# A change to a kernel

A Trainium2 kernel in raw Bass. Each change is traced through the code before it is run; then its result is given, and at the end why.

## The inputs

From the reference program:

~~~python
kernel_name = 'mk_adaln_d1_jaxref_r4_884b7f'
~~~

The reference program's inputs, by name, type and shape:

~~~text
L0_attn_x: float32 [2, 1024, 512]
L0_attn_Wq: float32 [512, 2048]
L0_attn_Wk: float32 [512, 512]
L0_attn_Wv: float32 [512, 512]
L0_attn_Wo: float32 [2048, 512]
L0_ffn_w_gate_up: float32 [4096, 512]
L0_ffn_w_proj: float32 [512, 2048]
L0_c: float32 [2, 512]
L0_wmod: float32 [512, 3072]
~~~

## The kernel

This version passes the check below. Parts that the changes do not touch are left out, as marked.

~~~python
from contextlib import ExitStack
import concourse.bass as bass
import numpy as np
from concourse import mybir
ALU = mybir.AluOpType
ACT = mybir.ActivationFunctionType
AX = mybir.AxisListType
F32 = mybir.dt.float32
F32R = mybir.dt.float32r
BF16 = mybir.dt.bfloat16
P = 128
B, S, E = 2, 1024, 512
T = B * S
H, KVH, D = 32, 8, 64
GQ = H // KVH
HID = 4 * E
QG = 64
CT = E // P
NCH = T // 512
ST = S // P
NEG = -1.0e30
LN_EPS = 1e-5
# ... lines 23 to 33 left out
class Chain:
    def __init__(self, eng, sem, base=0):
        self.eng, self.sem, self.base, self.n = eng, sem, base, 0
    def done(self, ins):
        self.n += 1
        return ins.then_inc(self.sem, 1)
    def wait(self):
        self.eng.wait_ge(self.sem, self.base + self.n)
    def step(self, ins):
        self.done(ins)
        self.wait()
def rsqrt_steps(link, dve, act_sqrt, var, tmp, out):
    act_sqrt()
    link(dve.reciprocal(out, tmp))
    link(dve.tensor_tensor(tmp, out, out, ALU.mult))
    link(dve.tensor_tensor(tmp, tmp, var, ALU.mult))
    link(dve.tensor_scalar(tmp, tmp, -0.5, 1.5, ALU.mult, ALU.add))
    link(dve.tensor_tensor(out, out, tmp, ALU.mult))
def prologue(nc, x, c, wmod, ident_in, gates_dram, ident, modT, hT_hi, hT_lo, prefetch):
    with ExitStack() as ctx:
        sb = lambda n, s, d: ctx.enter_context(nc.sbuf_tensor(n, s, d))
        sem = lambda n: ctx.enter_context(nc.semaphore(n))
# ... lines 56 to 62 left out
        xn = sb("xn", [P, 2, 4, E], F32)
        bst = sb("bst", [P, 4, 6], F32)
        mv = sb("mv", [P, 4, 2], F32)
        var = sb("var", [P, 4], F32)
        tmp = sb("tmp", [P, 4], F32)
        rstd = sb("rstd", [P, 4], F32)
        h32 = sb("h32", [P, CT, 512], F32)
# ... lines 70 to 73 left out
        x_in = [sem("a_x_in0"), sem("a_x_in1")]
# ... lines 75 to 80 left out
        link_dve, var_ready, sqrt_done = sem("a_link"), sem("a_var"), sem("a_sqrt")
        xn_ready, tr_done, h_ready, split_done = sem("a_xn"), sem("a_tr"), sem("a_h"), sem("a_split")
# ... lines 83 to 132 left out
        def _(dve):
            chain = Chain(dve, link_dve)
            def statistics(n):
                dve.wait_ge(x_in[n % 2], 16 * (n // 2 + 1))
                for t in range(4):
                    chain.done(dve.bn_stats(bst[:, t, :], xt[:, n % 2, t, :]))
                chain.wait()
                for t in range(4):
                    chain.done(dve.bn_aggr(mv[:, t, :], bst[:, t, :]))
                chain.wait()
                dve.tensor_scalar(var[:], mv[:, :, 1], LN_EPS, None, ALU.add).then_inc(var_ready, 1)
            def normalise(n):
                def root():
                    dve.wait_ge(sqrt_done, n + 1)
                rsqrt_steps(chain.step, dve, root, var[:], tmp[:], rstd[:])
                if n >= 2:
                    dve.wait_ge(tr_done, CT * (n - 1))
                for t in range(4):
                    i = dve.tensor_scalar(xn[:, n % 2, t, :], xt[:, n % 2, t, :], mv[:, t, 0:1], rstd[:, t:t + 1],
                                          ALU.subtract, ALU.mult)
                i.then_inc(xn_ready, 1)
            def split(n):
                cols = slice(512 * n, 512 * n + 512)
                for k in range(CT):
                    dve.wait_ge(h_ready, CT * n + k + 1)
                    dve.tensor_tensor(hT_lo[:, k, cols], h32[:, k, :], hT_hi[:, k, cols].bitcast(F32),
                                      ALU.subtract).then_inc(split_done, 1)
            def mod_vectors(layer):
                m = ps[:, MOD_BANK, 0:2 * CT * B].rearrange("p (v k b) -> p v k b", v=2, k=CT)
                dve.wait_ge(mod_done, layer + 1)
                dve.tensor_copy(modT[:, 2 * layer], m[:, 0]).then_inc(modT_done, 1)
                dve.tensor_scalar(modT[:, 2 * layer + 1], m[:, 1], 1.0, None, ALU.add).then_inc(modT_done, 1)
# ... lines 165 to 186 left out
            dve.scalar_tensor_tensor(out=graw[:], in0=graw[:], scalar=0.25, in1=gsgn[:], op0=ALU.max,
                                     op1=ALU.mult).then_inc(gates_done, 1)
        @block.tensor
        def _(pe):
            def transposes(n):
                pe.wait_ge(xn_ready, n + 1)
                for k in range(CT):
# ... lines 194 to 197 left out
                    i.then_inc(tr_done, 1)
# ... lines 199 to 215 left out
            pe.transpose(ps[:, C_BANK, 0:B * CT], cs_rows[:], ident[0:B * CT, 0:B * CT]).then_inc(c_turned, 1)
# ... lines 217 to 231 left out
PAIRS = 8
# ... lines 233 to 235 left out
ROWS = [(0, 0), (0, 1), (0, 2), (0, 3), (1, 0), (1, 1), (1, 2), (1, 3)]
# ... lines 237 to 239 left out
RB = PAIRS * len(ROWS)
ROWS_BEFORE = 8
X_USES = [("kv", 1, 1, 1), ("v", 1, 0, 7), ("qx", 1, 0, 9), ("qx", 1, 1, 14), ("qy", 1, 0, 19), ("qy", 1, 1, 24),
# ... lines 243 to 245 left out
LAST_ROW = {("qx", 0): 39, ("qy", 0): 55, ("qx", 1): 7, ("qy", 1): 23}
X_BODY = len(X_USES)
DEN_COLS = 32
UNITS, UNIT_STEPS = 6, 12
# ... lines 250 to 256 stand in the diff
        self.upto = [sum(amounts[:n + 1]) for n in range(len(amounts))]
        self.early = self.per - sum(amounts[:here]) if here is not None else 0
    def await_(self, eng, g, n):
        n, more = n % len(self.upto), n // len(self.upto)
        value = g * self.per + (self.upto[n] + self.early + more * self.per)
        if not (isinstance(value, int) and value <= 0):
            eng.wait_ge(self.sem, value)
WN = GQ * D + 2 * D
def load_weights(sp, wq, wk, wv, w_raw, w_in, g):
    for w, at, n in ((wq, 0, GQ * D), (wk, GQ * D, D), (wv, GQ * D + D, D)):
# ... lines 267 to 273 stand in the diff
        w_hi = sb("w_hi", [P, CT, WN], F32R)
        w_lo = sb("w_lo", [P, CT, WN], F32R)
        ident_r = sb("ident_r", [P, P], F32R)
# ... lines 277 to 281 left out
        k_hh = sb("k_hh", [P, B, S], F32R)
        k_l0 = sb("k_l0", [P, B, S], F32R)
        v_hl = sb("v_hl", [P, B, ST, P], F32R)
# ... lines 285 to 291 stand in the diff
        den = sb("den", [P, 2, len(ROWS)], F32)
        rd = sb("rd_b", [P, 2, DEN_COLS], F32)
        rd_turned = sb("rd_turned", [P, 2, DEN_COLS], F32)
# ... lines 295 to 301 left out
        ps = ctx.enter_context(nc.psum_tensor("ps_b", [P, 8, 512], F32))
        consts_ready, pads_ready, k_scaled, whi_ready, w_ready = [sem(n) for n in (
            "consts_ready", "pads_ready", "k_scaled", "whi_ready", "w_ready")]
# ... lines 305 to 311 stand in the diff
            "swapped", "rotated", "qhi_ready", "qlo_ready", "q_placed")]
        rd_ready, rd_flipped, rd_out = [sem(n) for n in ("rd_ready", "rd_flipped", "rd_out")]
        rd_in = [sem("rd_in%d" % i) for i in range(2)]
        wf_in, abs_ready, sign_ready, gsum_ready, gscale_ready, above_ready, picked, hat_ready, dif_ready, mag_ready, tern_ready, tern_out = [
            sem("t_" + n) for n in ("in", "abs", "sign", "gsum", "gscale", "above", "picked", "hat", "dif", "mag", "tern", "out")]
        block = ctx.enter_context(nc.Block())
# ... lines 318 to 321 left out
        blocks_o, blocks_a, blocks_s = [Events(s, [1] * (2 * PAIRS), None) for s in (o_copied, o_added, o_scaled)]
        blocks_shift, blocks_rd, blocks_out = [[Events(s, [16] * PAIRS, None) for s in pair] for pair in (o_shifted, rd_in, o_out)]
# ... lines 324 to 340 left out
        pairs_rd, pairs_flip = [Events(s, [1] * PAIRS, None) for s in (rd_ready, rd_flipped)]
        pairs_out = Events(rd_out, [64] * PAIRS, None)
# ... lines 343 to 349 left out
        class Body:
            def __init__(self, g, low, high):
                self.g, self.low, self.high = g, low, high
            def holds(self, back, first, last):
                return first <= self.low - back and self.high - back <= last
            def rows(self, T, delay):
# ... lines 356 to 433 left out
        def _(sp):
            ot_g = ot_dram.rearrange("(g h d) t -> g d h t", g=KVH, h=GQ)
            def store(g, n):
# ... lines 437 to 439 left out
                to = ot_g[bass.ds(g, 1), :, :, cols].rearrange("g d h t -> (g d) h t")
                blocks_s.await_(sp, g, n)
                sp.dma_start(to, o_sb[0:D, n % 2, :].rearrange("d (h t) -> d h t", h=GQ)).then_inc(o_out[n % 2], 16)
# ... lines 443 to 456 left out
            def save_den(g, n):
                pairs_flip.await_(sp, g, n)
                for b in range(P // DEN_COLS):
                    rows = slice(DEN_COLS * b, DEN_COLS * b + DEN_COLS)
                    sp.dma_start(rden_dram[n % 2, :, rows], rd_turned[rows.start:rows.start + len(ROWS), n % 2, :]).then_inc(rd_out, 16)
            def spread_den(g, n):
                if n % 2 == 0:
                    pairs_out.await_(sp, g, n // 2)
                row = rden_dram[n // 2 % 2, GQ * (n % 2):GQ * (n % 2) + GQ, :].rearrange("(o h) q -> o (h q)", o=1)
                blocks_s.await_(sp, g, n - 2)
                sp.dma_start(rd_all[:, n % 2, :], row.broadcast_to([D, GQ * P])).then_inc(rd_in[n % 2], 16)
            def step(body, T):
# ... lines 469 to 473 left out
                    save_den(g, n)
                for k in range(2):
                    for g, n in body.pairs(T, 5 + 2 * k):
# ... lines 477 to 488 stand in the diff
            pe.wait_ge(consts_ready, 2)
            pe.wait_ge(pads_ready, 2)
            def await_x(g, n):
# ... lines 492 to 514 left out
            def turn_values(g, n):
                for t in range(ST):
                    i = pe.transpose(ps[:, X_BANK, t * D:(t + 1) * D], rot_c[D:P, t // 4, t % 4 * P:t % 4 * P + P],
                                     ident[D:P, D:P])
# ... lines 519 to 542 left out
            def turn(g, T):
                unit, parity, i, j, column, block_ = tile_of(T)
# ... lines 545 to 551 left out
            def values(g, T):
                unit, parity, i, j, column, block_ = tile_of(T)
# ... lines 554 to 562 left out
            def step(body, T):
# ... lines 564 to 577 left out
        def _(act):
# ... lines 579 to 581 left out
            act.copy(ident_r[:], ident[:]).then_inc(consts_ready, 1)
# ... lines 583 to 585 left out
            def shift(g, n):
                blocks_o.await_(act, g, n)
                act.dma_start(o_low[:, n % 2, :], o_sb[D:P, n % 2, :]).then_inc(o_shifted[n % 2], 16)
# ... lines 589 to 596 left out
            def copy_out(g, n):
# ... lines 598 to 600 left out
                act.copy(o_sb[:, n % 2, :], ps[:, O_BANK, :]).then_inc(o_copied, 1)
            def exponentials(g, r):
                unit, parity, i, h, column, k = row_of(r)
# ... lines 604 to 606 left out
                act.activation(p_32[:, parity, h, column * P:column * P + nk], s, ACT.Exp, bias=negm[:, k:k + 1], scale=1.0,
                               accum_out=den[:, parity, k:k + 1]).then_inc(p_ready, 1)
            def step(body, T):
# ... lines 610 to 657 left out
        def _(dve):
            dve.wait_ge(consts_in, 48)
            dve.wait_ge(pads_ready, 2)
            def low(g, T):
                tiles_hi.await_(dve, g, T)
                dve.tensor_tensor(p_lo[:, T % P_RING, :], ps[:, T_BANK + T % 2, :], p_hi[:, T % P_RING, :].bitcast(F32),
                                  ALU.subtract).then_inc(plo_ready, 1)
# ... lines 665 to 670 left out
            def rotary_products(g, n):
# ... lines 672 to 674 left out
                rows = D if kind == "kv" else P
# ... lines 676 to 684 left out
                dve.tensor_tensor(out[1], src, by[1], ALU.mult).then_inc(x_used, 1)
            def step(body, T):
# ... lines 687 to 691 left out
                for g, n, _ in body.uses(T, 1, kinds=("v",)):
                    unit = X_USES[n][1]
                    v_high.await_(dve, g, V.index(n))
                    dve.tensor_tensor(v_hl[:, unit, :, D:P], ps[:, X_BANK, :].rearrange("p (t d) -> p t d", d=D),
                                      v_hl[:, unit, :, 0:D].bitcast(F32), ALU.subtract).then_inc(x_used, 1)
# ... lines 697 to 705 left out
                for g, u in body.units(T, 4):
                    units_abs.await_(dve, g, u)
                    dve.tensor_reduce(gsum[:], w_abs[:].rearrange("p (g e) -> p g e", e=QG), AX.X,
                                      ALU.add).then_inc(gsum_ready, 1)
                for g, u in body.units(T, 5):
                    units_sum.await_(dve, g, u)
                    dve.tensor_scalar(gscale[:], gsum[:], 1.0 / QG, 1e-8, ALU.mult, ALU.max).then_inc(gscale_ready, 1)
                for g, u in body.units(T, 6):
                    units_scale.await_(dve, g, u)
                    dve.tensor_scalar(above[:], gscale[:], ROUND_HALF, None, ALU.mult).then_inc(above_ready, 1)
                for g, u in body.units(T, 7):
                    units_above.await_(dve, g, u)
                    units_out.await_(dve, g, u - 1)
                    dve.tensor_tensor(w_hat[:].rearrange("p (g e) -> p g e", e=QG), w_abs[:].rearrange("p (g e) -> p g e", e=QG),
                                      above[:].unsqueeze(2).broadcast_to([P, NG, QG]), ALU.is_gt).then_inc(picked, 1)
                if body.split(T, W_LOW):
                    splits_hi.await_(dve, body.g, 0)
                    dve.tensor_tensor(w_lo[:], w_raw[:], w_hi[:].bitcast(F32), ALU.subtract).then_inc(w_ready, 1)
            bodies(dve, step)
        @block.gpsimd
        def _(pool):
# ... lines 727 to 729 left out
            def step(body, T):
                for g, n in body.blocks(T, LAG + 3):
                    blocks_shift[n % 2].await_(pool, g, n // 2)
                    pool.tensor_tensor(o_sb[0:D, n % 2, :], o_sb[0:D, n % 2, :], o_low[:, n % 2, :],
                                       ALU.add).then_inc(o_added, 1)
                for g, n in body.blocks(T, LAG + 4):
                    blocks_a.await_(pool, g, n)
                    blocks_rd[n % 2].await_(pool, g, n // 2)
                    pool.tensor_tensor(o_sb[0:D, n % 2, :], o_sb[0:D, n % 2, :], rd_all[:, n % 2, :], ALU.mult).then_inc(o_scaled, 1)
                for g, n, _ in body.uses(T, 6, kinds=("kv", "qx", "qy")):
                    rows, buf = D if X_USES[n][0] == "kv" else P, buf_of(n)
                    buf_swap[buf].await_(pool, g, BUF[buf].index(n))
                    pool.tensor_tensor(rot_c[0:rows, buf, :], rot_c[0:rows, buf, :], rot_x[0:rows, buf, :],
                                       ALU.add).then_inc(rotated[buf], 1)
                for g, n, _ in body.uses(T, 8, kinds=("kv",)):
                    _, unit, part, _ = X_USES[n]
                    kv_hi.await_(pool, g, KV.index(n))
                    pool.tensor_tensor(k_l0[0:D, unit, kv_cols(part)], rot_c[0:D, part, :],
                                       k_hh[0:D, unit, kv_cols(part)].bitcast(F32), ALU.subtract).then_inc(k_ready, 1)
                for g, n, _ in body.uses(T, 8, kinds=("qx", "qy")):
# ... lines 750 to 752 left out
                    pool.tensor_tensor(rot_x[:, buf, :].bitcast(F32R), rot_c[:, buf, :], rot_s[:, buf, :],
                                       ALU.subtract).then_inc(qlo_ready[buf], 1)
                for g, u in body.units(T, 8):
                    units_picked.await_(pool, g, u)
                    hat = w_hat[:].rearrange("p (g e) -> p g e", e=QG)
                    pool.tensor_tensor(hat, hat, gscale[:].unsqueeze(2).broadcast_to([P, NG, QG]), ALU.mult).then_inc(hat_ready, 1)
                for g, u in body.units(T, 9):
                    units_hat.await_(pool, g, u)
                    pool.tensor_tensor(w_hat[:], w_hat[:], w_abs[:], ALU.subtract).then_inc(dif_ready, 1)
                for g, u in body.units(T, 10):
                    units_dif.await_(pool, g, u)
                    pool.tensor_tensor(w_hat[:], w_abs[:], w_hat[:], ALU.add).then_inc(mag_ready, 1)
                for g, u in body.units(T, 11):
                    units_mag.await_(pool, g, u)
                    units_sign.await_(pool, g, u)
                    pool.tensor_tensor(w_hat[:], w_hat[:], w_sign[:], ALU.mult).then_inc(tern_ready, 1)
            bodies(pool, step)
KT = H * D // P
MT = HID // P
HALF = 256
HT = HALF // P
PIECE = 4
PH = KT // PIECE
NPC = 2 * PH
RING = 2
O_RING = 4
# ... lines 779 to 789 stand in the diff
        xt = sb("xt_c", [P, 2, HT, E], F32)
        x2 = sb("x2_c", [P, 2, HT, E], F32)
        free = sb("free", [P, 1], F32)
        w_tern = sb("w_tern_c", [P, 2, 1024], BF16)
        ident_b = sb("ident_b", [P, P], BF16)
        ps = ctx.enter_context(nc.psum_tensor("ps_c", [P, 2, HT, 512], F32))
# ... lines 796 to 803 stand in the diff
        def chunks(eng, body):
            body(0, True)
            with eng.Fori(1, NCH) as n:
# ... lines 807 to 816 stand in the diff
                i, p = divmod(s, PH)
                k = slice(p * PIECE, (p + 1) * PIECE)
                sp.dma_start(o_raw[:, s % O_RING], ot_n[bass.ds(n, 1), :, i, k].rearrange("n p k t -> (n p) k t")).then_inc(o_in[s % O_RING], 16)
            def body(n, first):
                for s in range(NPC):
                    i, p = divmod(s, PH)
                    if not (first and s < O_RING):
                        sp.wait_ge(olo_ready, n * NPC + (s + 1 - O_RING))
                    load_piece(n, s)
# ... lines 826 to 842 stand in the diff
                for s in range(NPC):
                    i, p = divmod(s, PH)
                    if first and i == 0:
# ... lines 846 to 849 left out
                    for t in range(HT):
                        for k in range(PIECE):
                            hi = o_hi[:, s % RING, k, t * P:(t + 1) * P]
                            lo = o_lo[:, s % RING, k, t * P:(t + 1) * P]
                            kk = p * PIECE + k
                            pe.matmul(ps[:, i, t, :], hi, wo_hi[:, kk, :], start=(kk == 0), stop=False)
                            pe.matmul(ps[:, i, t, :], hi, wo_lo[:, kk, :], start=False, stop=False)
# ... lines 857 to 860 left out
            def turn(n, first, unit):
                pe.wait_ge(tern_in[unit % 2], n * (16 * TERNS // 2) + 16 * (unit // 2 + 1))
# ... lines 863 to 870 left out
        def _(act):
            act.copy(ident_b[:], ident[:]).then_inc(id_ready, 1)
            gu_n = tern_gu.rearrange("(h n v r p) d -> n p h v r d", h=2, n=NCH, v=2, p=P)
            wp_n = tern_p.rearrange("(n p) (j h) -> n p j h", p=P, j=2)
            def load_tern(n, u):
                if u < GU_TERNS:
                    src = gu_n[bass.ds(n, 1), :, u // 2, u % 2].rearrange("n p r d -> (n p) r d")
                    dst = w_tern[:, u % 2].rearrange("p (r d) -> p r d", r=2)
                else:
                    src = wp_n[bass.ds(n, 1), :, u - GU_TERNS, :].rearrange("n p h -> (n p) h")
                    dst = w_tern[:, u % 2]
                act.dma_start(dst, src).then_inc(tern_in[u % 2], 16)
            def output_weights(i):
                act.wait_ge(wo_in[i % 2], 16 * (i // 2 + 1))
                act.copy(wo_hi[:, 2 * i:2 * i + 2, :], wo_raw[:, i % 2]).then_inc(wo_hi_ready, 1)
            def body(n, first):
                load_tern(n, 0)
                load_tern(n, 1)
                for s in range(NPC):
# ... lines 890 to 895 left out
                    act.copy(o_hi[:, s % RING], o_raw[:, s % O_RING]).then_inc(ohi_ready, 1)
# ... lines 897 to 903 left out
            x_n = x.rearrange("(n i t p) e -> n p i t e", n=NCH, i=2, p=P)
            def load_rows(n, first, i):
                if not first:
                    act.wait_ge(x2_ready, 2 * n + (i - 1))
                act.dma_start(ga[:, i], gates_dram[0, bass.ds(n, 1), :].broadcast_to([P, E])).then_inc(ga_in[i], 16)
                act.dma_start(xt[:, i], x_n[bass.ds(n, 1), :, i].rearrange("n p t e -> (n p) t e")).then_inc(x_in[i], 16)
            def copy_turned(n, unit):
                act.wait_ge(turned, n * TERNS + (unit + 1))
                if unit < GU_TERNS:
                    dst = gu_b.rearrange("p (n v r h c) -> p n v r h c", n=NCH, v=2, r=2, h=2)
                    dst = dst[:, bass.ds(n, 1), unit % 2, :, unit // 2].rearrange("p n r c -> p (n r) c")
                    src = ps_t[:, unit % 2, :].rearrange("p (r c) -> p r c", r=2)
                else:
                    j0 = (unit - GU_TERNS) * 8
                    dst = wp_b.rearrange("p (m n c) -> p n m c", m=MT, n=NCH)
                    dst = dst[:, bass.ds(n, 1), j0:j0 + 8, :].rearrange("p n m c -> p (n m) c")
# ... lines 920 to 925 stand in the diff
        @block.vector
        def _(dve):
            def output_weights(i):
                dve.wait_ge(wo_hi_ready, i + 1)
                dve.tensor_tensor(wo_lo[:, 2 * i:2 * i + 2, :], wo_raw[:, i % 2], wo_hi[:, 2 * i:2 * i + 2, :].bitcast(F32),
                                  ALU.subtract).then_inc(wo_ready, 1)
            def add_residual(n, first, i):
                n_ = n if i == 0 else n - 1
                dve.wait_ge(ga_in[i], 16 * (n_ + 1))
                dve.wait_ge(x_in[i], 16 * (n_ + 1))
                if not first:
                    dve.wait_ge(x2_out[i], 16 * (n_ + i))
                dve.wait_ge(piece_done, n_ * NPC + (i + 1) * PH)
                dve.tensor_tensor(x2[:, i], ps[:, i], ga[:, i].unsqueeze(1).broadcast_to([P, HT, E]), ALU.mult).then_inc(y_used, 1)
                dve.wait_ge(y_used, 2 * n_ + (i + 1))
                dve.tensor_tensor(x2[:, i], x2[:, i], xt[:, i], ALU.add).then_inc(x2_ready, 1)
            def body(n, first):
                for s in range(NPC):
# ... lines 944 to 947 left out
                    dve.tensor_tensor(o_lo[:, s % RING], o_raw[:, s % O_RING], o_hi[:, s % RING].bitcast(F32),
                                      ALU.subtract).then_inc(olo_ready, 1)
                    if s == PH:
                        add_residual(n, first, 0)
# ... lines 952 to 960 stand in the diff
        gu = gu_f.rearrange("p (m h k c) -> p m h k c", m=MT, h=2, k=CT)
        wp = wp_f.rearrange("p (m e) -> p m e", m=MT)
        gu_b = gu_bf.rearrange("p (m h k c) -> p m h k c", m=MT, h=2, k=CT)
# ... lines 964 to 971 stand in the diff
        a_32 = sb("a_32", [P, 2, 512], F32)
        a_hi = sb("a_hi", [P, 2, 512], F32R)
        a_lo = sb("a_lo", [P, 2, 512], F32R)
        sq = sb("sq", [P, 512], F32)
        ssq = sb("ssq", [P, 512], F32)
        gb = sb("gb", [P, E], F32)
        ones = sb("ones", [P, 1], F32)
        free = sb("free_d", [P, 1], F32)
# ... lines 980 to 1000 stand in the diff
            with eng.Fori(0, (NCH - 2) // 2) as i:
# ... lines 1002 to 1015 stand in the diff
                sp.wait_ge(out_ready, n)
                sp.dma_start(out_n[bass.ds(n - 1, 1)].rearrange("n p t e -> (n p) t e"), y[:]).then_inc(out_done, 16)
            def body(n, parity, first, last):
# ... lines 1019 to 1027 stand in the diff
        @block.tensor
        def _(pe):
            def down(n, first, m):
                if first:
                    pe.wait_ge(wp_ready, m + 1)
                pe.wait_ge(alo_ready, n * MT + (m + 1))
                for t in range(4):
# ... lines 1035 to 1037 left out
                    pe.matmul(ps[:, Y_BANK + t, :], a_hi[:, m % 2, cols], wp[:, m, :], start=(m == 0), stop=False)
                    i = pe.matmul(ps[:, Y_BANK + t, :], a_lo[:, m % 2, cols], wp[:, m, :], start=False, stop=(m == MT - 1))
                i.then_inc(used, 1)
            def turn_rows(n, free):
                pe.wait_ge(xn_ready, n + 1)
                for k in range(CT):
                    if free and k % 2 == 0:
                        pe.wait_ge(a_ready, (n - 1) * MT + (PREP_AT - 1 + k // 2))
                    for t in range(4):
                        i = pe.transpose(ps[:, G_BANK + k, t * P:(t + 1) * P], xn[:, t, k * P:(k + 1) * P], ident[:])
                i.then_inc(tr_done, 1)
# ... lines 1049 to 1054 left out
            def body(n, parity, first, last):
                for m in range(MT):
# ... lines 1057 to 1059 left out
                    if m in (PREP_AT, PREP_AT + 1) and not last:
                        pe.wait_ge(h32_ready, (n + 1) * CT + 2 * (m - PREP_AT + 1))
                    if first:
                        pe.wait_ge(gu_ready, m + 1)
# ... lines 1064 to 1067 left out
                    for half, ready in ((0, gate_ready), (1, up_ready)):
                        for k in range(CT):
                            if m == 0 and half == 0:
                                pe.wait_ge(h_ready, CT * n + (k + 1))
                            pe.matmul(ps[:, bank + half, :], gu[:, m, half, k, :], h_hi[:, parity, k, :], start=(k == 0), stop=False)
                            i = pe.matmul(ps[:, bank + half, :], gu[:, m, half, k, :], h_lo[:, parity, k, :], start=False, stop=(k == CT - 1))
# ... lines 1074 to 1082 left out
            sum_squares(NCH)
        def modulate(act, n):
            act.wait_ge(tr_done, n + 1)
            act.wait_ge(mod_picked, n + 1)
# ... lines 1087 to 1095 stand in the diff
                act.wait_ge(rms_ready, n)
                act.activation(tmp[:, 1], var[:, 1], ACT.Sqrt).then_inc(rms_sqrt, 1)
            def weights(m):
                if m == 0:
                    act.copy(gu_last[:], gu_b[:, MT - 1]).then_inc(gu_saved, 1)
                if m >= MT // 2:
                    act.wait_ge(gu_ready, m)
# ... lines 1103 to 1109 stand in the diff
            def body(n, parity, first, last):
                for m in range(MT):
# ... lines 1112 to 1118 stand in the diff
                        weights(m + 2)
                    act.wait_ge(gate_ready, n * MT + (m + 1))
                    if not (first and m < 2):
                        act.wait_ge(a_ready, n * MT + (m - 1))
# ... lines 1123 to 1128 left out
            rms_root(NCH)
        @block.gpsimd
        def _(pool):
            pool.memset(ones[:], 1.0).then_inc(one_ready, 1)
            pool.memset(free[:], 0.0).then_inc(out_done, 16)
            def body(n, parity, first, last):
                for m in range(MT):
                    pool.wait_ge(a_ready, n * MT + (m + 1))
                    if m == 0:
                        if not first:
                            pool.wait_ge(ssq_turned, n)
                        pool.tensor_tensor(ssq[:], a_32[:, 0, :], a_32[:, 0, :], ALU.mult).then_inc(ssq_ready, 1)
                    else:
                        pool.wait_ge(ssq_ready, n * MT + m)
                        pool.tensor_tensor(sq[:], a_32[:, m % 2, :], a_32[:, m % 2, :], ALU.mult).then_inc(sq_ready, 1)
                        pool.wait_ge(sq_ready, n * (MT - 1) + m)
                        pool.tensor_tensor(ssq[:], ssq[:], sq[:], ALU.add).then_inc(ssq_ready, 1)
# ... lines 1146 to 1171 stand in the diff
                dve.wait_ge(h_split, n * CT + (k + 1))
                dve.tensor_tensor(h_lo[:, parity, k, :], xn[:, k, :], h_hi[:, parity, k, :].bitcast(F32), ALU.subtract).then_inc(h_ready, 1)
            def finish(n, between):
                dve.wait_ge(ssq_turned, n)
                dve.tensor_scalar(var[:, 1], ps[:, G_BANK + 2, 0:4], 1.0 / HID, RMS_EPS, ALU.mult, ALU.add).then_inc(rms_ready, 1)
                chain = Chain(dve, link_rms, (n - 1) * RMS_LINKS)
                rsqrt_steps(chain.step, dve, lambda: dve.wait_ge(rms_sqrt, n), var[:, 1], tmp[:, 1], rstd[:, 1])
                between()
                dve.wait_ge(used, MT * n)
                dve.wait_ge(gb_in, 16 * n)
                dve.wait_ge(out_done, 16 * n)
                for t in range(4):
                    dve.scalar_tensor_tensor(out=y[:, t, :], in0=ps[:, Y_BANK + t, :], scalar=rstd[:, 1, t:t + 1],
                                             in1=gb[:], op0=ALU.mult, op1=ALU.mult).then_inc(y_used, 1)
            def add_residual(n, parity):
                dve.wait_ge(y_used, 4 * n)
                dve.tensor_tensor(y[:], y[:], x2[:, parity], ALU.add).then_inc(out_ready, 1)
            def weights(m):
                if m == 0:
                    dve.tensor_copy(wp_last[:], wp_b[:, MT - 1]).then_inc(wp_saved, 1)
                if m >= MT // 2:
                    dve.wait_ge(wp_ready, m)
                if m == MT - 1:
                    dve.wait_ge(wp_saved, 1)
                dve.tensor_copy(wp[:, m], wp_last[:] if m == MT - 1 else wp_b[:, m]).then_inc(wp_ready, 1)
            def body(n, parity, first, last):
                def low(m):
                    dve.wait_ge(ahi_ready, n * MT + (m + 1))
                    dve.tensor_tensor(a_lo[:, m % 2, :], a_32[:, m % 2, :], a_hi[:, m % 2, :].bitcast(F32),
                                      ALU.subtract).then_inc(alo_ready, 1)
                for m in range(MT):
# ... lines 1203 to 1210 left out
                    dve.tensor_tensor(a_32[:, m % 2, :], ps[:, G_BANK + 2 * (m % 2) + 1, :], sg[:, m % 2, :],
                                      ALU.mult).then_inc(a_ready, 1)
                    if m == 0 and not first:
                        finish(n, lambda: low(0))
# ... lines 1215 to 1223 stand in the diff
            for n in range(NCH):
# ... lines 1225 to 1232 stand in the diff
            finish(NCH, lambda: None)
            add_residual(NCH, (NCH - 1) % 2)
def transformer_block(nc, x, wq, wk, wv, wo, w_gu, w_p, c, wmod, cos_in, sin_in, mask_in, ident_in, out):
    rows = x.rearrange("b s e -> (b s) e")
    out_rows = out.rearrange("b s e -> (b s) e")
    dram = lambda n, s, d: nc.dram_tensor(n, s, d).ap()
    gates_dram = dram("gates", (2, NCH, E), F32)
    attention_out = dram("attention_out", (P + H * D, T), F32)
    ot_dram = attention_out[P:, :]
    rden_dram = dram("reciprocals", (2, len(ROWS), P), F32)
    ternary = dram("ternary", (P + 2 * HID, E), BF16)
    tern_gu = ternary[P:, :]
    tern_p = dram("ternary_down", (P + E, HID), BF16)[P:, :]
    x2_dram = dram("residual", (D + T, E), F32)[D:, :]
# ... lines 1247 to 1252 stand in the diff
            w_raw = ctx.enter_context(nc.sbuf_tensor("w_raw", [P, CT, WN], F32))
            cos = ctx.enter_context(nc.sbuf_tensor("cos", [P, S], F32))
            sin = ctx.enter_context(nc.sbuf_tensor("sin", [P, S], F32))
            mask = ctx.enter_context(nc.sbuf_tensor("mask", [P, P], F32))
            consts_in, w_in = ctx.enter_context(nc.semaphore("b_consts_in")), ctx.enter_context(nc.semaphore("b_w_in"))
            def prefetch(sp):
                load_weights(sp, wq, wk, wv, w_raw, w_in, 0)
                for dst, src in ((cos, cos_in), (sin, sin_in), (mask, mask_in)):
# ... lines 1261 to 1267 stand in the diff
            gu_b = sb("gu_b", [P, CT * 2 * HID], BF16)
            o_hi = sb("o_hi", [P, RING, PIECE, HALF], F32R)
# ... lines 1270 to 1279 stand in the diff
    import concourse.bacc as bacc
    from concourse.bass_utils import run_bass_kernel_spmd
    nc = bacc.Bacc("TRN2", target_bir_lowering=False, num_devices=1, dynamic_dma_scratch_size=4096)
# ... lines 1283 to 1289 left out
    out = nc.dram_tensor("out", (B, S, E), F32, kind="ExternalOutput").ap()
# ... lines 1291 to 1293 left out
~~~

## The check

Each version is built for the chip and then run in the instruction-level simulator with its race detector on. The run must end, and the outputs must be finite and agree with the reference within bounds. A version can fail by a data race, a semaphore race, a deadlock, NaN or inf, wrong values, a read of memory that it has not written, or a refusal by the build. The simulator fills memory that was never written with NaN and refuses most reads of bytes that still belong to an earlier tile. The race detector takes semaphore waits and drains, with what follows from them, as order. Queue order serves between TensorE's matmuls and transposes, except in the row-tile case below; on another engine it does not order a compute instruction's write after an earlier compute instruction's read, whatever the distance. It also counts as data races, when nothing orders them, two engines on one PSUM bank and 32-partition quadrant, reads included; two matmuls from different row tiles of one tiling mode into one bank and quadrant; and two Pool instructions in which different Q7 cores both read or both write the same 16 partitions, the cores being counted from each operand's start partition. A wait on an engine's compute instruction covers its earlier compute instructions. Most reads of SBUF or PSUM bytes last written under another tensor's name are refused, padding included.

## Change 1, to the kernel above

~~~diff
--- before.py
+++ after.py
@@ -250,7 +250,7 @@
 UW = 512
 NG = UW // QG
 START = 28
-W_HIGH, W_LOW, W_LOAD = 28, 29, 2
+W_HIGH, W_LOW, W_LOAD, WO_LOAD = 28, 29, 2, 4
 class Events:
     def __init__(self, sem, amounts, here):
         self.sem, self.per = sem, sum(amounts)
@@ -267,7 +267,7 @@
         src = w.rearrange("(k p) (g n) -> g p k n", p=P, g=KVH)
         sp.dma_start(w_raw[:, :, at:at + n], src[bass.ds(g, 1)].rearrange("g p k n -> (g p) k n")).then_inc(w_in, 16)
 def attention(nc, wq, wk, wv, w_gu, w_p, consts_in, w_in, w_raw, cos, sin, mask, ident, hT_hi, hT_lo, ot_dram, rden_dram,
-              tern_gu, tern_p):
+              tern_gu, tern_p, o_sb, o_out, load_first_weights):
     with ExitStack() as ctx:
         sb = lambda n, s, d: ctx.enter_context(nc.sbuf_tensor(n, s, d))
         sem = lambda n: ctx.enter_context(nc.semaphore("b_" + n))
@@ -285,7 +285,6 @@
         p_32 = sb("p_32", [P, 2, GQ, 9 * P], F32)
         p_hi = sb("p_hi", [P, P_RING, 512], F32R)
         p_lo = sb("p_lo", [P, P_RING, 512], F32R)
-        o_sb = sb("o_sb", [P, 2, 512], F32)
         o_low = sb("o_low", [D, 2, 512], F32)
         rd_all = sb("rd_all", [D, 2, 512], F32)
         negm = sb("negm", [P, len(ROWS)], F32)
@@ -305,7 +304,7 @@
         s_ready, max_ready, p_ready, t_ready, phi_ready, plo_ready, pv_done = [sem(n) for n in (
             "s_ready", "max_ready", "p_ready", "t_ready", "phi_ready", "plo_ready", "pv_done")]
         o_copied, o_added, o_scaled = sem("o_copied"), sem("o_added"), sem("o_scaled")
-        o_shifted, o_out = [[sem("%s%d" % (n, i)) for i in range(2)] for n in ("o_shifted", "o_out")]
+        o_shifted = [sem("o_shifted%d" % i) for i in range(2)]
         x_ready, x_used, vt_ready, khi_ready, k_ready, vhi_ready = [sem(n) for n in (
             "x_ready", "x_used", "vt_ready", "khi_ready", "k_ready", "vhi_ready")]
         swapped, rotated, qhi_ready, qlo_ready, q_placed = [[sem("%s%d" % (n, i)) for i in range(2)] for n in (
@@ -477,12 +476,12 @@
                         spread_den(g, 2 * n + k)
                 for g, n in body.blocks(T, LAG + 5):
                     store(g, n)
+                if T == WO_LOAD and body.holds(0, KVH - 1, KVH - 1):
+                    load_first_weights(sp)
                 if T == W_LOAD and body.holds(0, 0, KVH - 2):
                     sp.wait_ge(w_ready, body.g + 1)
                     load_weights(sp, wq, wk, wv, w_raw, w_in, body.g + 1)
             bodies(sp, step)
-            for n in range(2):
-                sp.wait_ge(o_out[n], 16 * PAIRS * KVH)
             sp.wait_ge(tern_out, 16 * UNITS * KVH)
         @block.tensor
         def _(pe):
@@ -779,11 +778,10 @@
 TERN_AT = (0, 1, 2, 3, 4, 5)
 TURN_LAG, COPY_LAG = 1, 2
 TERNS, GU_TERNS = 6, 4
-def project_outputs(nc, x, wo, tern_gu, tern_p, ot_dram, gates_dram, x2_dram, ident, wo_lo, o_hi, o_lo, gu_b, wp_b):
+def project_outputs(nc, x, wo, tern_gu, tern_p, ot_dram, gates_dram, x2_dram, ident, wo_lo, o_hi, o_lo, gu_b, wp_b, wo_raw, wo_in, o_out, x2_out, rows):
     with ExitStack() as ctx:
         sb = lambda n, s, d: ctx.enter_context(nc.sbuf_tensor(n, s, d))
         sem = lambda n: ctx.enter_context(nc.semaphore(n))
-        wo_raw = sb("wo_raw", [P, 2, 2, E], F32)
         wo_hi = sb("wo_hi", [P, KT, E], F32R)
         o_raw = sb("o_raw", [P, O_RING, PIECE, HALF], F32)
         ga = sb("ga", [P, 2, E], F32)
@@ -796,8 +794,7 @@
         ps_t = ctx.enter_context(nc.psum_tensor("ps_t", [P, 2, 1024], BF16))
         wo_hi_ready, wo_ready, ohi_ready, olo_ready, piece_done, y_used, x2_ready = [sem("c_" + n) for n in (
             "wo_hi", "wo", "ohi", "olo", "piece_done", "y_used", "x2_ready")]
-        wo_in, tern_in, ga_in, x_in, x2_out = [[sem("c_%s%d" % (n, i)) for i in range(2)] for n in (
-            "wo_in", "tern_in", "ga_in", "x_in", "x2_out")]
+        tern_in, ga_in, x_in = [[sem("c_%s%d" % (n, i)) for i in range(2)] for n in ("tern_in", "ga_in", "x_in")]
         o_in = [sem("c_o_in%d" % i) for i in range(O_RING)]
         turned, tern_out, id_ready = [sem("c_" + n) for n in ("turned", "tern_out", "id")]
         block = ctx.enter_context(nc.Block())
@@ -807,10 +804,8 @@
                 body(n, False)
         @block.sync
         def _(sp):
-            def load_wo(i):
-                sp.dma_start(wo_raw[:, i % 2], wo[2 * i * P:2 * (i + 1) * P, :].rearrange("(k p) n -> p k n", p=P)).then_inc(wo_in[i % 2], 16)
-            load_wo(0)
-            load_wo(1)
+            for parity in range(2):
+                sp.wait_ge(o_out[parity], 16 * (PAIRS * (KVH - 1) + PAIRS // 2))
             ot_n = ot_dram.rearrange("(k p) (n i t) -> n p i k t", p=P, n=NCH, i=2)
             x2_n = x2_dram.rearrange("(n i t p) e -> n p i t e", n=NCH, i=2, p=P)
             def load_piece(n, s):
@@ -826,17 +821,21 @@
                     if first and s < PH - 1:
                         for j in (2 * s + 2, 2 * s + 3):
                             sp.wait_ge(wo_ready, j - 1)
-                            load_wo(j)
+                            load_output_weights(sp, wo, wo_raw, wo_in, j)
                     if s == NPC - 1 or (s == PH - 1 and not first):
                         store(n, 0 if s > PH else 1)
+                if first:
+                    for parity in range(2):
+                        sp.wait_ge(o_out[parity], 16 * PAIRS * KVH)
             def store(n, i):
                 n_ = n if i == 0 else n - 1
                 sp.wait_ge(x2_ready, 2 * n + (1 if i == 0 else 0))
                 sp.dma_start(x2_n[bass.ds(n_, 1), :, i].rearrange("n p t e -> (n p) t e"), x2[:, i]).then_inc(x2_out[i], 16)
             chunks(sp, body)
+            for i in range(2):
+                sp.wait_ge(x2_out[i], 16 * (1 + i))
+            rows.load(sp, x2_dram, 0, 0)
             store(NCH, 1)
-            for i in range(2):
-                sp.wait_ge(x2_out[i], 16 * (NCH + i))
         @block.tensor
         def _(pe):
             def body(n, first):
@@ -920,6 +919,7 @@
                     src = ps_t[:, unit % 2, :].rearrange("p (m c) -> p m c", m=8)
                 act.copy(dst, src).then_inc(tern_out, 1)
             chunks(act, body)
+            rows.root(act, 0)
         @block.gpsimd
         def _(pool):
             pool.memset(free[:], 0.0).then_inc(x2_out[1], 16)
@@ -952,9 +952,50 @@
                     elif s == 0 and not first:
                         add_residual(n, False, 1)
             chunks(dve, body)
+            rows.statistics(dve, 0, 0)
+            rows.normalise(dve, 0, 0)
             add_residual(NCH, False, 1)
 PREP_AT = 8
-def feed_forward(nc, x2_dram, gates_dram, out, ident, modT, gu_bf, wp_bf, gu_f, wp_f):
+class Rows:
+    LN_LINKS = 8 + 5
+    def __init__(self, nc, ctx):
+        sb = lambda n, s: ctx.enter_context(nc.sbuf_tensor(n, s, F32))
+        sem = lambda n: ctx.enter_context(nc.semaphore("d_" + n))
+        self.x2, self.xn = sb("x2_d", [P, 2, 4, E]), sb("xn_d", [P, 4, E])
+        self.bst, self.mv = sb("bst_d", [P, 4, 6]), sb("mv_d", [P, 4, 2])
+        self.var, self.tmp, self.rstd = [sb(n + "_d", [P, 2, 4]) for n in ("var", "tmp", "rstd")]
+        self.x2_in = [sem("x2_in0"), sem("x2_in1")]
+        self.link, self.var_ready, self.sqrt_done, self.xn_ready = [sem(n) for n in ("link_ln", "var", "sqrt", "xn")]
+    def load(self, sp, x2_dram, n, parity):
+        x2_n = x2_dram.rearrange("(n t p) e -> n p t e", n=NCH, p=P)
+        sp.dma_start(self.x2[:, parity], x2_n[bass.ds(n, 1)].rearrange("n p t e -> (n p) t e")).then_inc(self.x2_in[parity], 16)
+    def loads(self, n, parity):
+        return (n - 1) * 8 + 16 if parity else n * 8 + 16
+    def statistics(self, dve, n, parity, between=None):
+        chain = Chain(dve, self.link, n * self.LN_LINKS)
+        dve.wait_ge(self.x2_in[parity], self.loads(n, parity))
+        for t in range(4):
+            chain.done(dve.bn_stats(self.bst[:, t, :], self.x2[:, parity, t, :]))
+        chain.wait()
+        if between is not None:
+            between()
+        for t in range(4):
+            chain.done(dve.bn_aggr(self.mv[:, t, :], self.bst[:, t, :]))
+        chain.wait()
+        dve.tensor_scalar(self.var[:, 0], self.mv[:, :, 1], LN_EPS, None, ALU.add).then_inc(self.var_ready, 1)
+    def root(self, act, n):
+        act.wait_ge(self.var_ready, n + 1)
+        act.activation(self.tmp[:, 0], self.var[:, 0], ACT.Sqrt).then_inc(self.sqrt_done, 1)
+    def normalise(self, dve, n, parity):
+        chain = Chain(dve, self.link, n * self.LN_LINKS + 8)
+        rsqrt_steps(chain.step, dve, lambda: dve.wait_ge(self.sqrt_done, n + 1), self.var[:, 0], self.tmp[:, 0], self.rstd[:, 0])
+        for t in range(4):
+            i = dve.tensor_scalar(self.xn[:, t, :], self.x2[:, parity, t, :], self.mv[:, t, 0:1], self.rstd[:, 0, t:t + 1],
+                                  ALU.subtract, ALU.mult)
+        i.then_inc(self.xn_ready, 1)
+def load_output_weights(sp, wo, wo_raw, wo_in, i):
+    sp.dma_start(wo_raw[:, i % 2], wo[2 * i * P:2 * (i + 1) * P, :].rearrange("(k p) n -> p k n", p=P)).then_inc(wo_in[i % 2], 16)
+def feed_forward(nc, x2_dram, gates_dram, out, ident, modT, gu_bf, wp_bf, gu_f, wp_f, rows, x2_out):
     with ExitStack() as ctx:
         sb = lambda n, s, d: ctx.enter_context(nc.sbuf_tensor(n, s, d))
         sem = lambda n: ctx.enter_context(nc.semaphore(n))
@@ -964,8 +1005,7 @@
         wp_b = wp_bf.rearrange("p (m e) -> p m e", m=MT)
         gu_last = sb("gu_last", [P, 2, CT, P], BF16)
         wp_last = sb("wp_last", [P, E], BF16)
-        x2 = sb("x2_d", [P, 2, 4, E], F32)
-        xn = sb("xn_d", [P, 4, E], F32)
+        x2, xn, var, tmp, rstd, xn_ready = rows.x2, rows.xn, rows.var, rows.tmp, rows.rstd, rows.xn_ready
         h_hi = sb("h_hi", [P, 2, CT, 512], F32R)
         h_lo = sb("h_lo", [P, 2, CT, 512], F32R)
         sg = sb("sg", [P, 2, 512], F32)
@@ -980,21 +1020,15 @@
         y = sb("y", [P, 4, E], F32)
         mod_n = sb("mod_n", [P, NCH, 2, CT], F32)
         modc = sb("modc", [P, 2, CT], F32)
-        bst = sb("bst_d", [P, 4, 6], F32)
-        mv = sb("mv_d", [P, 4, 2], F32)
-        var = sb("var_d", [P, 2, 4], F32)
-        tmp = sb("tmp_d", [P, 2, 4], F32)
-        rstd = sb("rstd_d", [P, 2, 4], F32)
         ps = ctx.enter_context(nc.psum_tensor("ps_d", [P, 8, 512], F32))
         Y_BANK, G_BANK = 0, 4
-        (gu_saved, wp_saved, gu_ready, wp_ready, gb_in, link_ln, link_rms, var_ready, sqrt_done, xn_ready, tr_done, h32_ready,
+        (gu_saved, wp_saved, gu_ready, wp_ready, gb_in, link_rms, tr_done, h32_ready,
          h_split, h_ready, gate_ready, up_ready, sg_ready, a_ready, ahi_ready, alo_ready, used, sq_ready, ssq_ready,
          ssq_turned, rms_ready, rms_sqrt, mod_spread, mod_picked, y_used, out_ready, out_done, one_ready) = [
              sem("d_" + n) for n in (
-                 "gu_saved", "wp_saved", "gu", "wp", "gb_in", "link_ln", "link_rms", "var", "sqrt", "xn", "tr", "h32",
+                 "gu_saved", "wp_saved", "gu", "wp", "gb_in", "link_rms", "tr", "h32",
                  "h_split", "h", "gate", "up", "sg", "a", "ahi", "alo", "used", "sq", "ssq",
                  "ssqT", "rms", "rms_sqrt", "mod_spread", "mod_picked", "y_used", "out", "out_done", "one")]
-        x2_in = [sem("d_x2_in0"), sem("d_x2_in1")]
         block = ctx.enter_context(nc.Block())
         def chunks(eng, body):
             body(0, 0, True, False)
@@ -1002,14 +1036,9 @@
                 body(2 * i + 1, 1, False, False)
                 body(2 * i + 2, 0, False, False)
             body(NCH - 1, (NCH - 1) % 2, False, True)
-        def loads(n, parity):
-            return (n - 1) * 8 + 16 if parity else n * 8 + 16
         @block.sync
         def _(sp):
-            x2_n = x2_dram.rearrange("(n t p) e -> n p t e", n=NCH, p=P)
             out_n = out.rearrange("(n t p) e -> n p t e", n=NCH, p=P)
-            def load_x2(n, parity):
-                sp.dma_start(x2[:, parity], x2_n[bass.ds(n, 1)].rearrange("n p t e -> (n p) t e")).then_inc(x2_in[parity], 16)
             def load_gb(n):
                 sp.dma_start(gb[:], gates_dram[1, bass.ds(n, 1), :].broadcast_to([P, E])).then_inc(gb_in, 16)
             def store(n):
@@ -1019,9 +1048,11 @@
                 if not first:
                     store(n)
                 if not last:
-                    load_x2(n + 1, 1 - parity)
+                    rows.load(sp, x2_dram, n + 1, 1 - parity)
                 load_gb(n)
-            load_x2(0, 0)
+                if first:
+                    for i in range(2):
+                        sp.wait_ge(x2_out[i], 16 * (NCH + i))
             chunks(sp, body)
             store(NCH)
             sp.wait_ge(out_done, 16 * (NCH + 1))
@@ -1087,9 +1118,6 @@
             for k in range(CT):
                 act.activation(xn[:, k, :], ps[:, G_BANK + k, :], ACT.Identity,
                                bias=modc[:, 0, k:k + 1], scale=modc[:, 1, k:k + 1]).then_inc(h32_ready, 1)
-        def ln_root(act, n):
-            act.wait_ge(var_ready, n + 1)
-            act.activation(tmp[:, 0], var[:, 0], ACT.Sqrt).then_inc(sqrt_done, 1)
         @block.scalar
         def _(act):
             def rms_root(n):
@@ -1103,7 +1131,6 @@
                 if m == MT - 1:
                     act.wait_ge(gu_saved, 1)
                 act.copy(gu[:, m], gu_last[:] if m == MT - 1 else gu_b[:, m]).then_inc(gu_ready, 1)
-            ln_root(act, 0)
             for m in range(2):
                 weights(m)
             modulate(act, 0)
@@ -1112,7 +1139,7 @@
                     if m == 1 and not first:
                         rms_root(n)
                     if m == PREP_AT - 1 and not last:
-                        ln_root(act, n + 1)
+                        rows.root(act, n + 1)
                     if m == PREP_AT and not last:
                         modulate(act, n + 1)
                     if first and m + 2 < MT:
@@ -1146,26 +1173,14 @@
             chunks(pool, body)
         @block.vector
         def _(dve):
-            LN_LINKS, RMS_LINKS = 8 + 5, 5
-            def statistics(n, parity, first):
-                chain = Chain(dve, link_ln, n * LN_LINKS)
-                dve.wait_ge(x2_in[parity], loads(n, parity))
-                for t in range(4):
-                    chain.done(dve.bn_stats(bst[:, t, :], x2[:, parity, t, :]))
-                chain.wait()
-                if not first:
+            RMS_LINKS = 5
+            def pick_mod(n):
+                dve.tensor_copy(modc[:].unsqueeze(1), mod_n[:, bass.ds(n, 1)]).then_inc(mod_picked, 1)
+            def statistics(n, parity):
+                def between():
                     dve.wait_ge(h32_ready, CT * n)
-                dve.tensor_copy(modc[:].unsqueeze(1), mod_n[:, bass.ds(n, 1)]).then_inc(mod_picked, 1)
-                for t in range(4):
-                    chain.done(dve.bn_aggr(mv[:, t, :], bst[:, t, :]))
-                chain.wait()
-                dve.tensor_scalar(var[:, 0], mv[:, :, 1], LN_EPS, None, ALU.add).then_inc(var_ready, 1)
-            def normalise(n, parity):
-                chain = Chain(dve, link_ln, n * LN_LINKS + 8)
-                rsqrt_steps(chain.step, dve, lambda: dve.wait_ge(sqrt_done, n + 1), var[:, 0], tmp[:, 0], rstd[:, 0])
-                for t in range(4):
-                    i = dve.tensor_scalar(xn[:, t, :], x2[:, parity, t, :], mv[:, t, 0:1], rstd[:, 0, t:t + 1], ALU.subtract, ALU.mult)
-                i.then_inc(xn_ready, 1)
+                    pick_mod(n)
+                rows.statistics(dve, n, parity, between)
             def split(n, parity, k):
                 dve.wait_ge(h32_ready, n * CT + (k + 1))
                 dve.tensor_copy(h_hi[:, parity, k, :], xn[:, k, :]).then_inc(h_split, 1)
@@ -1215,9 +1230,9 @@
                     if m == 1 and not first:
                         add_residual(n, 1 - parity)
                     if m == PREP_AT - 3 and not last:
-                        statistics(n + 1, 1 - parity, False)
+                        statistics(n + 1, 1 - parity)
                     if m == PREP_AT - 2 and not last:
-                        normalise(n + 1, 1 - parity)
+                        rows.normalise(dve, n + 1, 1 - parity)
                     if PREP_AT <= m < PREP_AT + CT and not last:
                         split(n + 1, 1 - parity, m - PREP_AT)
                 low(MT - 1)
@@ -1225,8 +1240,7 @@
                 i = dve.tensor_copy(mod_n[:, n], modT[:, 2:4, :, n * B // NCH])
             i.then_inc(mod_spread, 1)
             dve.wait_ge(mod_spread, 1)
-            statistics(0, 0, True)
-            normalise(0, 0)
+            pick_mod(0)
             for k in range(CT):
                 split(0, 0, k)
             chunks(dve, body)
@@ -1247,6 +1261,13 @@
     with ExitStack() as outer:
         ident = outer.enter_context(nc.sbuf_tensor("ident", [P, P], F32))
         modT = outer.enter_context(nc.sbuf_tensor("modT", [P, 4, CT, B], F32))
+        wo_raw = outer.enter_context(nc.sbuf_tensor("wo_raw", [P, 2, 2, E], F32))
+        o_sb = outer.enter_context(nc.sbuf_tensor("o_sb", [P, 2, 512], F32))
+        wo_in, o_out, x2_out = [[outer.enter_context(nc.semaphore("%s%d" % (n, i))) for i in range(2)] for n in (
+            "c_wo_in", "b_o_out", "c_x2_out")]
+        def load_first_weights(sp):
+            for i in range(2):
+                load_output_weights(sp, wo, wo_raw, wo_in, i)
         with ExitStack() as ctx:
             hT_hi = ctx.enter_context(nc.sbuf_tensor("hT_hi", [P, CT, T], F32R))
             hT_lo = ctx.enter_context(nc.sbuf_tensor("hT_lo", [P, CT, T], F32R))
@@ -1261,7 +1282,8 @@
                     sp.dma_start(dst[:], src).then_inc(consts_in, 16)
             prologue(nc, rows, c, wmod, ident_in, gates_dram, ident, modT, hT_hi, hT_lo, prefetch)
             attention(nc, wq, wk, wv, w_gu, w_p, consts_in, w_in, w_raw, cos, sin, mask, ident, hT_hi, hT_lo, ot_dram,
-                      rden_dram, tern_gu, tern_p)
+                      rden_dram, tern_gu, tern_p, o_sb, o_out, load_first_weights)
+        ffn_rows = Rows(nc, outer)
         with ExitStack() as ctx:
             sb = lambda n, s, d: ctx.enter_context(nc.sbuf_tensor(n, s, d))
             wo_lo = sb("wo_lo", [P, KT, E], F32R)
@@ -1270,10 +1292,10 @@
             o_lo = sb("o_lo", [P, RING, PIECE, HALF], F32R)
             wp_b = sb("wp_b", [P, MT * E], BF16)
             project_outputs(nc, rows, wo, tern_gu, tern_p, ot_dram, gates_dram, x2_dram, ident,
-                            wo_lo, o_hi, o_lo, gu_b, wp_b)
+                            wo_lo, o_hi, o_lo, gu_b, wp_b, wo_raw, wo_in, o_out, x2_out, ffn_rows)
         gu = outer.enter_context(nc.sbuf_tensor("gu", [P, CT * 2 * HID], F32R))
         wp = outer.enter_context(nc.sbuf_tensor("wp", [P, MT * E], F32R))
-        feed_forward(nc, x2_dram, gates_dram, out_rows, ident, modT, gu_b, wp_b, gu, wp)
+        feed_forward(nc, x2_dram, gates_dram, out_rows, ident, modT, gu_b, wp_b, gu, wp, ffn_rows, x2_out)
 INPUTS = ["L0_attn_x", "L0_attn_Wq", "L0_attn_Wk", "L0_attn_Wv", "L0_attn_Wo", "L0_ffn_w_gate_up", "L0_ffn_w_proj",
           "L0_c", "L0_wmod"]
 def kernel(**inputs):
~~~

### Trace

1. The diff in order.
- Constants: `WO_LOAD = 4`.
- `attention`: takes `o_sb`, `o_out` and `load_first_weights`. Its own `o_sb` and `o_out` go, and so does the final wait on `o_out`. The last group's body issues two `wo_raw` loads at T == 4.
- `project_outputs`: `wo_raw`, `wo_in` and `x2_out` come from outside. SP first waits `o_out` >= 16*60 per parity, then 16*64 after the first chunk. The final wait `x2_out[i] >= 16 * (NCH + i)` becomes `16 * (1 + i)`, followed by `rows.load(…, 0, 0)` and `store(NCH, 1)`.
- ACT gains `rows.root(act, 0)`. DVE gains `rows.statistics` and `rows.normalise` before the last `add_residual`.
- Class `Rows`: `x2_d`, `xn_d`, `bst_d`, `mv_d`, `var_d`, `tmp_d`, `rstd_d` and six semaphores.
- `feed_forward`: uses these, drops its own load, root and statistics of chunk 0, and waits `x2_out` in its first body.
- `transformer_block`: `wo_raw`, `o_sb` and six semaphores are outer, and `Rows` is allocated after attention.

2. Early weights. `body.holds(0, KVH - 1, KVH - 1)` is 7 <= low and high <= 7. The existing `holds(0, 0, KVH - 2)` needs group 6 separable from group 7, so a body for 7 alone is consistent with it, though `bodies` is left out. Loads 0 and 1 raise `wo_in[0]` and `wo_in[1]` to 16 each. ACT waits `16 * (i // 2 + 1)` = 16 for i = 0, 1. Later loads j = 2..7 wait `wo_ready` >= j - 1. `wo_raw` is outer, so no attention tensor shares it. The count matches.

3. Is 60 enough for chunk 0? Each group has 16 blocks, 8 per parity. 16*(8*7+4) = 960 means seven whole groups and blocks 0 to 7 of the last. Those must cover tokens 0 to 511. The `cols` line is left out. `p_32` is 9*P wide, which suits pairs of query tiles i and 7-i inside one batch, four pairs per batch, so blocks 0 to 7 would be batch 0. Nothing printed contradicts it. The remaining stores are waited for before chunk 1, and `o_sb` now outlives them.

4. First row load. Chunk 0 of `x2_dram` needs `store(0, 0)` and the second half, stored at n = 1. `x2_out[0] >= 16` covers the former. `x2_out[1]` gets 16 from the Pool memset and 16 from that store, so `>= 32` covers the latter. Could a later store fill the count? `add_residual` waits `x2_out[i] >= 16 * (n_ + i)` before rewriting the slot, so stores on one semaphore are serial. Closed.

5. Deadlock among the tails? SP issues `rows.load` without needing the last residual. DVE waits `x2_in[0]` >= 16, then `sqrt_done` >= 1. ACT reaches `rows.root` after its chunks, which need only DVE work issued earlier. Then DVE does the last `add_residual`, `x2_ready` reaches 8, and `store(4, 1)` goes out. No cycle.

6. Link counts for n = 0: statistics makes 8 links, and normalise starts at base 8 and makes 5, so 13 = `LN_LINKS`. For n = 1 the base is 13. `xn_ready` is 1 before PE's `turn_rows`. `pick_mod(0)` gives `mod_picked` = 1 and later calls come through `between` after `h32_ready`. These agree.

7. Space in `project_outputs`: 96 KiB for wo_lo, gu_b, o_hi, o_lo and wp_b. Then wo_hi 32, o_raw 16, ga 4, xt 8, x2 8, w_tern 4, wo_raw 8, o_sb 4, Rows about 24.2 and roughly 1 for the rest, so about 205 KiB. The scratch is set to 4096, against 224 KiB active. It fits. Attention's total cannot be formed.

8. Removed wait at the end of `project_outputs`. SP used to wait for `x2_out` 64 and 80, so every store had finished reading `x2_c` before the block and its tensors ended. Now `store(NCH, 1)` is the last instruction and nothing in this block waits for it. The count of `store(3, 0)`, `x2_out[0] >= 64`, is not awaited in this block either. By the Trainium skill (DMA: Bandwidth & Descriptors) only the full semaphore count says that a DMA has finished. What reuses the bytes of `x2_c`?

9. Offsets from the place after `Rows`. The stack layout is what the overlay of `gu` on `gu_b` relies on: 32+32+8+8+16 = 96 KiB against `gu` 64 + `wp` 32.
- Project: five tensors end at 98304, wo_hi at 131072, o_raw at 147456, ga at 151552, xt at 159744. `x2_c[:, 0]` is 159744 to 163840 and `x2_c[:, 1]` is 163840 to 167936.
- Feed forward: gu and wp end at 98304, gu_last 100352, wp_last 101376, h_hi 117760, h_lo 134144, sg 138240, a_32 142336, a_hi 146432, a_lo 150528, sq 152576, ssq 154624, gb 156672. Then come ones and free_d (4 bytes each plus padding), y about 156680 to 164872, and mod_n about 164872 to 165000, followed by modc.
So `mod_n` and `modc` lie inside `x2_c[:, 1]`, and `y` covers all of `x2_c[:, 0]` and the start of `x2_c[:, 1]`. Padding of tens of bytes does not change this, because `mod_n` has nearly 3 KiB of room to the end.

10. Who orders those writes after the stores? DVE in `feed_forward` starts with `dve.tensor_copy(mod_n[:, n], modT[...])`, with no wait before it. The only waits on `x2_out` at the final counts are SP's: `if first: ... sp.wait_ge(x2_out[i], 16 * (NCH + i))`, placed after the `rows.load` of chunk 1 and `load_gb(0)`. Nothing signals DVE from them before `mod_n`. A barrier at the block's end orders the engines' instructions, but SP has only issued the DMA by then, and issue is not completion. The DMA reads four 512-column rows' worth, i.e. all of `x2_c[:, 1]`, while DVE overwrites bytes of it.

11. Would `y` be protected? `finish(1)` waits `ssq_turned`, `used`, `gb_in >= 16` and `out_done >= 16`. `gb_in` comes from `load_gb(0)`, issued before SP's `x2_out` wait, and `out_done` from the Pool memset. None is signalled from behind that wait. `y` shares bytes with `x2_c` too, but is written later.

12. DRAM side. The chunk 1 load precedes SP's full wait. Its halves need `x2_out[0]` >= 32 and `x2_out[1]` >= 48. The last residuals waited 48 and 64 on DVE before the block ended, so it is covered. Chunks 2 and 3 follow the full wait. Closed.

13. Weighing. The counts of steps 2 to 7 and 12 hold, with step 3 resting partly on omitted lines. The early end of `x2_c`'s lifetime does not hold: the final store's SBUF read and the DVE write of `mod_n` share bytes with no wait between them. What could save it is a block end that waits for DMAs, or a different placement by the builder. The forecast is a data race reported on `mod_n` against the last residual store.

Verdict before the run: it fails with a data race (chance of passing: 17 in 100).

### Result

The version read memory that it had not written, or went out of bounds.

~~~text
RuntimeError: Attempt to read data for sbuf tensor x2_c (id: 73) accessed memory that's potentially conflicting with
  - mod_n (line 1000, 
~~~

## Trying a fix

Step 10 found it: the refused read of `x2_c` is the last store's, still pending when DVE writes `mod_n`; the message is cut after line 1000. DVE can wait for both final `x2_out` counts before that write, which also puts `modc` and step 11's `y` behind the stores.

~~~diff
--- before.py
+++ after.py
@@ -1237,4 +1237,6 @@
                         split(n + 1, 1 - parity, m - PREP_AT)
                 low(MT - 1)
+            for i in range(2):
+                dve.wait_ge(x2_out[i], 16 * (NCH + i))
             for n in range(NCH):
                 i = dve.tensor_copy(mod_n[:, n], modT[:, 2:4, :, n * B // NCH])
~~~

`x2_out` ends at 64 and 80, four stores each plus 16 from the Pool memset on parity 1. All stores are issued before `feed_forward` starts, so the wait cannot deadlock, and no later increment can race with it. DVE makes the first writes of `mod_n`, `modc` and `y`, so all three follow the reads. No space is added. The early loads and chunk 0 statistics stay. The remaining risk is step 3's omitted column order, or a fault hidden until now. Chance of passing: 85 in 100.

The patched version passed the check.

The run confirms that the refusal is gone; the patched version was not run on a chip. The patch cures the fault: DVE's writes of `mod_n`, `modc` and `y` now follow every `x2_c` store. It gives up the overlap of those stores with the start of DVE's `feed_forward` work. Restoring SP's removed final wait would mend it too, but undo that part of the change. No run isolated `y`'s protection.

## Why change 1 failed

The rule, from the check text, is that most reads of bytes last written under another tensor's name are refused. In the passing kernel SP's final `sp.wait_ge(x2_out[i], 16 * (NCH + i))` protected the buffer before its scope ended.

A chip could be harmed: by the Trainium skill (DMA: Bandwidth & Descriptors) only the full semaphore count shows that a DMA is done, so a late read could store `mod_n` values as residual rows (not run).

The trace in hindsight. Steps 8 to 10 reached the pair that the message names. Step 13 went wrong by calling it "a data race reported on `mod_n`". It did not ask what the read sees if DVE writes first: bytes that now carry the name `mod_n`. The check text lists that refusal separately, so it was the case to weigh against a data race.

Step 10 also miscounts: `x2_c` is `[P, 2, HT, E]` with `HT` = 2, so the store reads two rows of 512 floats per partition, 4 KiB, not four.

In the patched version `store(3, 0)` is covered by the count on `x2_out[0]`.

To carry over. When a change moves a DMA's completion wait past the end of the scope that owns an SBUF tensor which the DMA reads or writes, add up which later tensor takes those bytes and whether its writer waits for the DMA. For a late read, weigh the refusal of a read under a foreign name as well as a data race.
